# Shorter uncompacted prefix in the GNN edge pipeline (RAW 112 to 80), with matching changes to when the self-loop types of the first typed groups are prepared

A Trainium2 kernel in Tile, reviewed for correctness before it was run.

## The reference

~~~python
import numpy as np
import jax
import jax.numpy as jnp
def _softmax(x, axis=-1):
    return jax.nn.softmax(x, axis=axis)
def _gelu(x):
    return jax.nn.gelu(x, approximate=True)
def _silu(x):
    return jax.nn.silu(x)
def _sigmoid(x):
    return jax.nn.sigmoid(x)
def _layernorm(x, axis=-1, eps=1e-05):
    m = jnp.mean(x, axis=axis, keepdims=True)
    v = jnp.var(x, axis=axis, keepdims=True)
    return (x - m) / jnp.sqrt(v + eps)
def _scatter_add(tgt, idx, src, axis=0):
    return tgt.at[idx].add(src)
def _segment_sum(src, seg, n):
    return jax.ops.segment_sum(src, seg, n)
kernel_name = 'mk_gnn_preln_d1_gnn_r8_06bf6d'
def setup_inputs(seed: int=0):
    np.random.seed(seed)
    _w = jnp.asarray
    def _rec_inputs():
        import jax
        import jax.numpy as jnp
        _gk = jax.random.key(seed)
        x = -0.0003713 + 1 * jax.random.normal(jax.random.fold_in(_gk, 1), (12500, 256), jnp.float32)
        _s = jax.random.randint(jax.random.fold_in(_gk, 2), (100000,), 0, 12500, jnp.int32)
        _d = jax.random.randint(jax.random.fold_in(_gk, 3), (100000,), 0, 12500, jnp.int32)
        _loop = jnp.arange(12500, dtype=jnp.int32)
        src = jnp.concatenate([_s, _d, _loop])
        dst = jnp.concatenate([_d, _s, _loop])
        _o = jnp.argsort(dst, stable=True)
        src = src[_o]
        dst = dst[_o]
        edge_type_8 = jax.random.randint(jax.random.fold_in(_gk, 12), (212500,), 0, 8, jnp.int32)
        return (x, src, dst, edge_type_8)
    x, src, dst, edge_type_8 = _rec_inputs()
    def _L0_gnn_setup():
        import jax, jax.numpy as jnp
        import numpy as np
        N_NODES = 6250
        N_EDGES = 100000
        IN_FEAT = 256
        OUT_FEAT = 256
        NUM_RELS = 8
        ALPHA = 0.5
        key = jax.random.key(seed)
        k1, k2, k3, k4, k5, k6 = jax.random.split(key, 6)
        x = jax.random.normal(k1, (N_NODES, IN_FEAT), dtype=jnp.float32)
        edge_index = jax.random.randint(k2, (2, N_EDGES), 0, N_NODES, dtype=jnp.int64)
        edge_type = jax.random.randint(k3, (N_EDGES,), 0, NUM_RELS, dtype=jnp.int64)
        gain = float(np.sqrt(2.0))
        lim_w = gain * float(np.sqrt(6.0 / (IN_FEAT + OUT_FEAT)))
        weight = jax.random.uniform(k4, (NUM_RELS, IN_FEAT, OUT_FEAT), dtype=jnp.float32, minval=-lim_w, maxval=lim_w)
        loop_weight = jax.random.uniform(k5, (IN_FEAT, OUT_FEAT), dtype=jnp.float32, minval=-lim_w, maxval=lim_w)
        h_bias = jnp.zeros((OUT_FEAT,), dtype=jnp.float32)
        return {'edge_index': edge_index, 'x': x, 'edge_type': edge_type, 'weight': weight, 'h_bias': h_bias, 'loop_weight': loop_weight}
    _L0_gnn_all = _L0_gnn_setup()
    _L0_gnn_in = {k: v for k, v in _L0_gnn_all.items() if k in ('weight', 'h_bias', 'loop_weight')}
    del _L0_gnn_all
    return {'x': x, 'src': src, 'dst': dst, 'edge_type_8': edge_type_8, 'L0_gnn_weight': _L0_gnn_in['weight'], 'L0_gnn_h_bias': _L0_gnn_in['h_bias'], 'L0_gnn_loop_weight': _L0_gnn_in['loop_weight']}
def reference(x, src, dst, edge_type_8, L0_gnn_weight, L0_gnn_h_bias, L0_gnn_loop_weight):
    import jax
    import jax.numpy as jnp
    def _L0_gnn_ref(edge_index, x, edge_type, weight, h_bias, loop_weight):
        import jax, jax.numpy as jnp
        import numpy as np
        N_NODES = 6250
        N_EDGES = 100000
        IN_FEAT = 256
        OUT_FEAT = 256
        NUM_RELS = 8
        ALPHA = 0.5
        num_nodes = x.shape[0]
        src, dst = (edge_index[0], edge_index[1])
        hx = jnp.einsum('ni,rio->rno', x, weight)
        msg = hx[edge_type, src]
        agg = jax.ops.segment_sum(msg, dst, num_segments=num_nodes)
        node_repr = agg * jnp.asarray(ALPHA, x.dtype) ** 0.5
        node_repr = node_repr + h_bias
        loop_message = x @ loop_weight
        node_repr = node_repr + loop_message * jnp.asarray(1.0 - ALPHA, x.dtype) ** 0.5
        return node_repr
    edge_index = jnp.stack([src, dst])
    h = jnp.maximum(_layernorm(x, axis=-1), 0.0)
    x = x + _L0_gnn_ref(edge_index, h, edge_type_8, L0_gnn_weight, L0_gnn_h_bias, L0_gnn_loop_weight)
    return x
_drawn_inputs = setup_inputs
def setup_inputs(seed=0):
    import zlib
    import numpy as np
    out = dict(_drawn_inputs(seed))
    spreads = {'L0_gnn_h_bias': (0.0, 0.31)}
    factors = {}
    for name, (base, spread) in spreads.items():
        noise = np.random.default_rng([zlib.crc32(name.encode()), seed]).standard_normal(out[name].shape)
        drawn = base * np.exp(spread * noise) if base else spread * noise
        out[name] = jnp.asarray(drawn.astype(out[name].dtype))
    for name, factor in factors.items():
        out[name] = (out[name] * factor).astype(out[name].dtype)
    return out
~~~

## The kernel before

This version passed the check below.

Parts that the change does not touch are left out, as marked.

~~~python
import dataclasses
from contextlib import ExitStack
import concourse.bass as bass
import concourse.tile as tile
from concourse import mybir
from concourse.masks import make_identity, make_lower_triangular
from concourse._compat import with_exitstack
F32 = mybir.dt.float32
BF16 = mybir.dt.bfloat16
U8 = mybir.dt.uint8
I32 = mybir.dt.int32
AF = mybir.ActivationFunctionType
ALU = mybir.AluOpType
AX = mybir.AxisListType
PSUM = bass.MemoryType.PSUM
DRAM = bass.MemoryType.DRAM
SYNC_DEP = mybir.DependencyInfo(mybir.DependencyClass.Sync, mybir.DependencyReason.DATA)
DVE = mybir.EngineType.DVE
SP = mybir.EngineType.SP
ACT = mybir.EngineType.Activation
P = 128
EPS = 1e-5
ALPHA = 0.5
XG = 4
EDGES = 271
TURN = 16
RAW = 112
SPAN = TURN * EDGES
BEFORE = 6
WIDE = 312
SHIFT = 6
LASTS = 22
PLACES = 32
TURNS = 256
NEAR = 8
WIN = 22
REACH = ((0, 13), (5, 17))
GROUP = 128
SLOTS = 6
CLEARED = 3
RING = GROUP * SLOTS
MSGS = 66
AHEAD = 64
STARTED = 24
STEEP = 2
NARROW = 170
SLOPE = 5
NEXT = 24
CLOSE = 8
SINGLE = 28
FETCH = 4
SOURCES = 32
BY_SP = (0, 2)
HOLD = 8
FAR = 36
COUNTERS = 4
LANDINGS = 68
QUAD = 4
LEAD = 4
PAIR = 2
LAG = 1
BANKS = 4
DELAY = 6
REST = 3
SOON = 8
BATCH = 4
SHARED = 3
ROWS = 6
FIRST = 4
LATE = 8
PREP = 232
LOADED = 20
EARLY = 44
SETTLE = 4
ROOM = 5
SHARE = 1.15
OVERDUE = 24
REGS = 16
class Plan:
    def __init__(self, N, E):
        U = PAIR * P
        first = RAW * U
        self.NU = NU = -(-E // U) if E <= first else RAW + -(-(E - first) // EDGES)
        self.EU = E - (NU - 1) * U if E <= first else E - first - (NU - RAW - 1) * EDGES
        self.NB = NB = 1 + -(-max(0, NU - RAW) // P)
        self.NT = NU * PAIR - (1 if self.EU <= P else 0)
        self.rate = N / E * EDGES
        s = 6.5 * (E / 4) ** 0.5 + EDGES
        lines = [(U, 0), (EDGES, first - RAW * EDGES)]
        last = (1.05 * EDGES, 1.05 * (first - RAW * EDGES) - 0.05 * E - 0.8 * EDGES + s)
        self.low = [(a * N / E, (b - s) * N / E) for a, b in [*lines, last]]
        self.high = [(a * N / E, (b + s) * N / E) for a, b in lines]
# ... lines 93 to 98 left out
        self.first = [
            max(0, min(int((s - WIN - 2 - b) / a) for a, b in self.high) - 1) if s else 0
            for s in self.starts]
        self.blocks = [
            [k for k in range(1, NB)
             if max(a * (RAW + P * (k - 1)) + b for a, b in self.low) <= e + NEAR
             and max(a * min(NU - 1, RAW + P * k - 1) + b for a, b in self.high) + WIN + LASTS + 2 >= s]
            for s, e in zip(self.starts[::XG], self.starts[XG::XG] + [N])]
        self.typed = min([q for q, b in enumerate(self.blocks) if b], default=len(self.blocks))
        assert XG * self.typed >= SLOTS
def general_path(tc, x, src, dst, etype, bias, out, h32, w, wl, ident):
    nc = tc.nc
    N, D = x.shape
    E = src.shape[0]
    KC = D // P
    R = w.shape[2] // D
    with tc.tile_pool(name="gd", bufs=1, space=DRAM) as gd, \
            tc.tile_pool(name="gc", bufs=1) as gc, \
            tc.tile_pool(name="gs", bufs=1) as gs, \
            tc.tile_pool(name="gp", bufs=1, space=PSUM) as gp:
        hx = gd.tile([N * R, D], F32, name="hx")
        acc = gd.tile([N + P, D], F32, name="gacc")
        before = gc.tile([P, P], F32, name="before")
        make_lower_triangular(nc, before, val=1.0, diag=False)
        spare = gc.tile([P, 1], F32, name="spare")
        nc.gpsimd.iota(spare, pattern=[[0, 1]], base=N, channel_multiplier=1,
                       allow_small_or_imprecise_dtypes=True)
        bias_bc = gc.tile([P, D], F32, name="bias_bc")
# ... lines 127 to 130 left out
        def nodes(d0, n):
            hr = gs.tile([P, D], F32, name="g_hr")
            nc.sync.dma_start(hr[:n], at(h32, d0, n))
            xr = gs.tile([P, D], F32, name="g_xr")
            nc.sync.dma_start(xr[:n], at(x, d0, n))
            pt = gp.tile([P, KC, P], F32, name="g_pt")
            for c in range(KC):
                nc.tensor.transpose(pt[:, c, :n], hr[:n, c * P : (c + 1) * P], ident[:n, :n])
            ht = gs.tile([P, KC, P], F32, name="g_ht")
            nc.vector.tensor_copy(ht[:, :, :n], pt[:, :, :n])
            ph = gp.tile([P, D], F32, name="g_ph")
# ... lines 142 to 146 left out
            hs = gs.tile([P, R, D], F32, name="g_hs")
            for r in range(R):
                pr = gp.tile([P, D], F32, name="g_pr")
# ... lines 150 to 156 left out
        def edges(e0, n):
            column = [[1, n], [1, 1]]
            c = {}
            for name, a in (("s", src), ("d", dst), ("t", etype)):
                i = gs.tile([P, 1], I32, name=f"g_{name}")
                nc.sync.dma_start(i[:n], at(a, e0, n).rearrange("(p q) -> p q", q=1))
                c[name] = gs.tile([P, 1], F32, name=f"g_{name}f")
                nc.vector.tensor_copy(c[name][:n], i[:n])
            row = gs.tile([P, P], I32, name="g_row")
            nc.sync.dma_start(row[:n, :n], at(dst, e0, n).unsqueeze(0).to_broadcast([n, n]))
            same = gs.tile([P, P], F32, name="g_same")
            nc.vector.tensor_copy(same[:n, :n], row[:n, :n])
            nc.vector.tensor_scalar(same[:n, :n], same[:n, :n], c["d"][:n], None, op0=ALU.is_equal)
            earlier = gs.tile([P, P], F32, name="g_earlier")
            nc.vector.tensor_mul(earlier[:n, :n], same[:n, :n], before[:n, :n])
            moved = gs.tile([P, 1], F32, name="g_moved")
            nc.vector.tensor_reduce(moved[:n], earlier[:n, :n], AX.X, ALU.max)
            away = gs.tile([P, 1], F32, name="g_away")
            nc.vector.tensor_sub(away[:n], spare[:n], c["d"][:n])
            nc.vector.tensor_mul(away[:n], away[:n], moved[:n])
            to = gs.tile([P, 1], I32, name="g_to")
            nc.vector.tensor_add(to[:n], away[:n], c["d"][:n])
            of = gs.tile([P, 1], I32, name="g_of")
            nc.vector.scalar_tensor_tensor(
                of[:n], c["s"][:n], float(R), c["t"][:n], op0=ALU.mult, op1=ALU.add)
            m = gs.tile([P, D], F32, name="g_m")
# ... lines 183 to 185 left out
            ps = gp.tile([P, D], F32, name="g_ps")
            nc.tensor.matmul(ps[:n], same[:n, :n], m[:n], start=True, stop=True)
            ss = gs.tile([P, D], F32, name="g_ss")
# ... lines 189 to 211 left out
):
    nc = tc.nc
    N, D = x.shape
    E = src.shape[0]
    R = weight.shape[0]
    KC = D // P
    C = R * WIN
    narrow = R * max(n for _, n in REACH)
    assert all(o + n <= WIN for o, n in REACH)
    assert KC * R * WIN <= 512
    plan = Plan(N, E)
    NT = plan.NT
    U = PAIR * P
    NU = plan.NU
    EU = plan.EU
    NB = plan.NB
    TB, SB = (R - 1).bit_length(), SHIFT
    assert R == 1 << TB and N << (TB + SB) < 1 << 24
    assert RAW <= P and RAW % REGS == 0 and WIDE - U < 1 << SB and SPAN < N and P % TURN == 0 and BEFORE + EDGES < WIDE
    scale = ALPHA**0.5
    loop_scale = (1.0 - ALPHA) ** 0.5
    dram = ctx.enter_context(tc.tile_pool(name="dram", bufs=1, space=DRAM))
    h32 = dram.tile([N, D], F32, name="h32")
    h32_bytes = h32.bitcast(U8).rearrange("n d -> (n d)").unsqueeze(0)
    const = ctx.enter_context(tc.tile_pool(name="const", bufs=1))
    ident = const.tile([P, P], F32, name="ident")
    eps = const.tile([P, 1], F32, name="eps")
    ones = const.tile([P, 1], F32, name="ones")
    w = const.tile([P, KC, R * D], F32, name="w")
    wl = const.tile([P, KC, D], F32, name="wl")
    low = const.tile([P, NB], F32, name="low")
    high = const.tile([P, NB], F32, name="high")
    counts = const.tile([P, NB], F32, name="counts")
    line = const.tile([P, XG * GROUP], F32, name="line")
    ones_b = const.tile([P, P], BF16, name="ones_b")
    zero = const.tile([P, 1], F32, name="zero")
    unused = const.tile([P, D], F32, name="unused")
    steps = const.tile([P, 1], F32, name="steps")
    most = const.tile([P, 1], F32, name="most")
    limit = const.tile([P, 1], F32, name="limit")
    flag = const.tile([1, 1], I32, name="flag")
    NK = -(-N // RING)
    wraps = const.tile([P, NK], F32, name="wraps")
    def row_of(u):
        return (0, u) if u < RAW else (1 + (u - RAW) // P, (u - RAW) % P)
    def place_of(t):
        u, i = divmod(t, PAIR)
# ... lines 259 to 261 left out
    with ExitStack() as main:
        ring = main.enter_context(tc.tile_pool(name="ringp", bufs=1))
        acc = ring.tile([P, KC, R, RING + 2 * WIN], F32, name="acc")
        ep = main.enter_context(tc.tile_pool(name="ep", bufs=1))
        rowp = main.enter_context(tc.tile_pool(name="rowp", bufs=ROWS))
        idx = main.enter_context(tc.tile_pool(name="idx", bufs=2))
        cols = main.enter_context(tc.tile_pool(name="cols", bufs=2))
        small = main.enter_context(tc.tile_pool(name="small", bufs=4))
        msgs = main.enter_context(tc.tile_pool(name="msgs", bufs=MSGS // PAIR))
        ohs = main.enter_context(tc.tile_pool(name="ohs", bufs=2 + LEAD // QUAD))
        early = main.enter_context(tc.tile_pool(name="early", bufs=1))
        marks = main.enter_context(tc.tile_pool(name="marks", bufs=1))
        selves = main.enter_context(tc.tile_pool(name="selves", bufs=SLOTS + 1))
        types = main.enter_context(tc.tile_pool(name="types", bufs=2))
        ps_e = main.enter_context(tc.tile_pool(name="ps_e", bufs=1, space=PSUM))
        banks = [ps_e.tile([P, 512], F32, name=f"ps{i}") for i in range(BANKS)]
        ps_c = main.enter_context(tc.tile_pool(name="ps_c", bufs=1, space=PSUM))
        fixed = ps_c.tile([P, 512], F32, name="fixed")
        iota_f = fixed[:, :C]
        packed = fixed[:, C : C + WIDE].bitcast(I32)
        assert C + WIDE <= 512
        ps_d = main.enter_context(tc.tile_pool(name="ps_d", bufs=1, space=PSUM))
        pt = ps_d.tile([P, 512], F32, name="pt")
        ps_o = main.enter_context(tc.tile_pool(name="ps_o", bufs=1, space=PSUM))
        outs = [ps_o.tile([P, 2, D], F32, name=f"po{i}") for i in range(2)]
        msg, oh, offsets, kind = {}, {}, {}, {}
        firsts, stops, loops, marked, typed, gidx, col = {}, {}, {}, {}, {}, {}, {}
        added, zeroed = {}, {}
        single, fetches = {}, {SP: [], ACT: []}
        counters = [tc.alloc_semaphore(f"rows{i}") for i in range(COUNTERS)]
        fetched, summed = {}, {}
        landings = [tc.alloc_semaphore(f"landed{i}") for i in range(LANDINGS)]
        landed = {}
        state = {"h32": None}
        runs = {}
        def in_run(kind, i, last):
            name, count = runs.get(kind, (None, 0))
            key = f"{kind}{count}"
            if last:
                if name is not None:
                    tc.declare_fence(i.ins, group=key)
                runs[kind] = (None, count + 1)
            else:
                tc.no_tile_sem_insts.add(i.ins.name)
                tc.add_to_no_dep_group(key, i.ins)
                runs[kind] = (key, count)
            return i
        def load_indices(b):
            nat = {name: ep.tile([P, WIDE + 1], I32, name=f"nat_{name}") for name in "std"}
            if b == 0:
# ... lines 312 to 314 left out
                return nat
            rows_ = min(P, NU - RAW - (b - 1) * P)
            first = RAW * U + (b - 1) * P * EDGES
            begins = [first + r * EDGES - BEFORE for r in range(rows_)]
            full = sum(e + WIDE + 1 <= E for e in begins)
            spans = [first + k * SPAN for k in range(-(-rows_ // TURN))]
            nat["spans"] = small.tile([P, 2], I32, name="spans")
# ... lines 322 to 351 left out
        def work_tile(got, name, tag, dtype=F32):
            got[name] = ep.tile(
# ... lines 354 to 357 left out
        def kept_sources(b, got):
            def keep():
                single[b] = idx.tile([P, P], I32, name="single")
# ... lines 361 to 371 left out
        def sources(b, got):
            if b == 0:
                def copy():
                    nc.vector.tensor_copy(work_tile(got, "sf", 2)[:, :U], got["s"][:, :U])
                return [copy, *turned(
                    got, "sf", lambda: gidx.setdefault(b, idx.tile([P, U], I32, name="gidx")))]
# ... lines 378 to 380 left out
            def spans():
                got["from_"] = small.tile([P, 1], F32, name="from_")
                nc.vector.tensor_tensor(got["from_"], got["spans"][:, 0:1], steps, op=ALU.add)
                got["kept"] = small.tile([P, 1], F32, name="kept")
# ... lines 385 to 389 left out
            def stays():
                nc.vector.tensor_scalar(
                    work_tile(got, "stay", 1), got["rise"], 0.0, None, op0=ALU.is_equal)
                firsts[b] = small.tile([P, 1], F32, name="firsts")
# ... lines 394 to 405 left out
            def unpacks():
# ... lines 407 to 409 left out
                nc.vector.tensor_scalar(
                    work_tile(got, "sf", 2)[:, :U], got["from"][:, :U], 0.0, float(N - 1),
                    op0=ALU.max, op1=ALU.min)
                nc.vector.tensor_single_scalar(
                    work_tile(got, "rest", 3, I32)[:, :U], packed[:, :U], (1 << (TB + SB)) - 1,
                    op=ALU.bitwise_and)
            return [rises, spans, stays, shifts, codes, packs, *compacted(got, TB, SB, WIDE), unpacks,
                    *turned(got, "sf", lambda: gidx.setdefault(b, idx.tile([P, U], I32, name="gidx"))),
                    *kept_sources(b, got)]
        def last_edges(b, got):
# ... lines 420 to 441 left out
            def number():
                got["ends"] = small.tile([P, 1], F32, name="number")
                nc.vector.tensor_reduce(got["ends"], got["end"][:, :EDGES], AX.X, ALU.add)
                stops[b] = small.tile([P, 1], F32, name="ends")
                nc.vector.tensor_tensor(stops[b], firsts[b], got["ends"], op=ALU.add)
            def kept():
                nc.vector.tensor_single_scalar(
                    work_tile(got, "kinds", 5, I32)[:, :LASTS], packed[:, :LASTS], 2 * R - 1,
                    op=ALU.bitwise_and)
                loops[b] = small.tile([P, 2, PLACES + LASTS], BF16, name="loops")
                nc.vector.memset(loops[b][:, 0, LASTS:PLACES], 0.0)
                nc.vector.scalar_tensor_tensor(
                    loops[b][:, 0, :LASTS], line[:, :LASTS], got["ends"], got["kinds"][:, :LASTS],
                    op0=ALU.is_lt, op1=ALU.mult)
            def begins():
                at = small.tile([P, LASTS], I32, name="at")
                nc.vector.tensor_scalar(at, line[:, :LASTS], firsts[b], None, op0=ALU.add)
                nc.vector.tensor_single_scalar(at, at, TURNS - 1, op=ALU.bitwise_and)
                nc.vector.tensor_copy(loops[b][:, 0, PLACES:], at)
                nc.vector.tensor_scalar(
                    loops[b][:, 1, :], loops[b][:, 0, :], -1.0, None, op0=ALU.mult)
            return [selves_, ends, moves, codes, packs, number,
                    *compacted(got, TB + 1, (EDGES - 1).bit_length(), EDGES), kept, begins]
        def columns(b, got):
            halves = [(slice(i * P, (i + 1) * P), o, n)
                      for i, (o, n) in enumerate(REACH if b < NB - 1 else ((0, WIN), (0, WIN)))]
            def bases():
                if b == 0:
                    got["first"] = got["d"][:, 0:1]
                else:
                    up = small.tile([P, 1], I32, name="up")
                    nc.vector.tensor_single_scalar(
                        up, got["rest"][:, 0:1], TB, op=ALU.logical_shift_right)
                    got["first"] = small.tile([P, 1], F32, name="first")
                    nc.vector.tensor_tensor(got["first"], up, got["from_"], op=ALU.add)
                got["base"] = small.tile([P, 1], F32, name="base")
                nc.vector.tensor_scalar(
                    got["base"], got["first"], low[:, b : b + 1], high[:, b : b + 1],
                    op0=ALU.max, op1=ALU.min)
            def plain():
                nc.vector.tensor_scalar(
# ... lines 483 to 503 left out
            def plain_sum():
                nc.vector.memset(counts[:, b : b + 1], 0.0)
                nc.vector.tensor_reduce(
                    counts[:RAW, b : b + 1], got["there"][:RAW, :U], AX.X, ALU.add)
            def offs():
                off = small.tile([P, 1], F32, name="off")
                nc.vector.tensor_tensor(off, got["from_"], got["base"], op=ALU.subtract)
                got["add"] = small.tile([P, PAIR], F32, name="add")
# ... lines 512 to 515 left out
            def fits():
                fit = got["fit"] = small.tile([P, 1], F32, name="fit")
# ... lines 518 to 520 left out
                far = small.tile([P, 4], F32, name="far")
# ... lines 522 to 535 left out
            def moved():
                work_tile(got, "col", 2)
                for i, (h, _, _) in enumerate(halves):
                    nc.vector.tensor_scalar(
                        got["col"][:, h], got["rest"][:, h], got["add"][:, i : i + 1], 0.0,
                        op0=ALU.add, op1=ALU.max)
            def to():
                for h, _, n in halves:
# ... lines 544 to 552 left out
            def sum_():
                got["valid"] = small.tile([P, 1], F32, name="valid")
# ... lines 555 to 560 left out
            if b == 0:
                return [
                    *kept_sources(b, got), bases, plain, plain_from, plain_to, plain_typed, plain_final, plain_sum, *turned(
                        got, "col", lambda: col.setdefault(b, cols.tile([P, U], F32, name="cols")))]
            return [bases, offs, fits, there, moved, to, final, valid, sum_, all_,
                    *turned(got, "col", lambda: col.setdefault(b, cols.tile([P, U], F32, name="cols")))]
        def places(b, got):
            def wraps_():
                got["wrapped"] = small.tile([P, NK], F32, name="wrapped")
                nc.vector.tensor_scalar(
                    got["wrapped"], wraps, got["base"][:, 0:1], None, op0=ALU.is_lt)
            def turns():
                got["turns"] = small.tile([P, 1], F32, name="turns")
                nc.vector.tensor_reduce(got["turns"], got["wrapped"], AX.X, ALU.add)
            def position():
                got["pos"] = small.tile([P, 1], F32, name="pos")
# ... lines 577 to 581 left out
            def keep():
                place[b] = small.tile([1, P], I32, name="offs")
                nc.vector.tensor_copy(place[b], pt[0:1, :P])
            return [wraps_, turns, position, lambda: shared(turn, [(2, keep)], wait=SETTLE)]
        def verdict(got):
            def count():
                got["count"] = small.tile([P, 1], F32, name="count")
# ... lines 589 to 606 left out
        def advance(t):
            if active:
                at, f, _ = active[0]
                if t is None and writes:
                    writes.pop(0)[2]()
                elif (t is None or at <= t) and not writes:
                    active.pop(0)
                    f()
                    if not active:
                        done["free"] = done["tile"] + ROOM
                return
            for k, (first, then, ready, at, of_step) in enumerate(jobs):
                if ready() and (t is None or max(at, done["free"]) <= t):
                    jobs.pop(k)
                    first()
                    active.extend((done["tile"] + d, f, of_step) for d, f in then)
                    return
        def step():
            while held():
                advance(None)
            done["step"] = True
            background.pop(0)[1]()
            done["step"] = False
        def held():
            return any(j[-1] for j in active) or any(j[-1] for j in jobs)
        def prepare(b):
            got = {}
# ... lines 634 to 646 left out
        def moments(rows_, n, then, begun=None):
            if not bunch:
                bunch.append(small.tile([P, 2 * BATCH, 6], F32, name="stats") if begun is None else begun)
# ... lines 650 to 671 left out
        def close():
            if not bunch:
                return []
            stats, parts = bunch[0], bunch[1:]
# ... lines 676 to 679 left out
            both = small.tile([P, 2 * BATCH, 3], F32, name="both")
            nc.vector.tensor_tensor(both[:, :k, :], halves[:, :, 0, :], halves[:, :, 1, :], op=ALU.add)
            spread = small.tile([P, 2 * BATCH], F32, name="spread")
# ... lines 683 to 687 left out
            rstd = small.tile([P, 2 * BATCH], F32, name="rstd")
            nc.scalar.activation(rstd[:, :k], spread[:, :k], AF.Sqrt, bias=eps, scale=1.0 / D)
            shift = small.tile([P, 2 * BATCH], F32, name="shift")
            def after():
# ... lines 692 to 697 left out
                for _, _, then in parts:
                    if then is not None:
                        then()
            return [after]
        xts = {}
        def load_rows(i):
            if i < len(pieces):
                _, k, n = pieces[i]
                xts[i] = rowp.tile([P, XG, D], F32, tag="rows", name="xt")
# ... lines 707 to 714 left out
        def room(t):
            both = msgs.tile([P, PAIR, D], F32, name="msg")
            for i in range(PAIR):
                msg[t + i] = both[:, i, :]
        def single_rows(t):
            return (t % SINGLE == SINGLE - 1 and t + 2 * NEAR < NT
                    and state["h32"] is not None and t // QUAD * QUAD >= state["h32"] + LATE + AHEAD)
        def begin_fetch(t):
            if t not in msg:
                room(t - t % PAIR)
            fetched[t] = len(fetched)
# ... lines 726 to 730 left out
        def gather(t):
            if t % PAIR == 0 and t not in msg:
                room(t)
            if t % QUAD:
                kind[t] = kind[t - 1]
            else:
                kind[t] = "h" if state["h32"] is not None and t >= state["h32"] + LATE else "x"
            table = {"h": h32, "x": x}[kind[t]]
            b, i, u = place_of(t)
            if single_rows(t) and t not in fetched and t - done["tile"] >= FAR:
                begin_fetch(t)
            if t in fetched:
# ... lines 743 to 752 left out
            if "unit" in latest:
                tc.add_manual_dep(
                    i.ins, latest["unit"], SYNC_DEP, reason="no faster than the sums")
        def goal(t):
            lead = max(NEXT, AHEAD - max(0, t - NARROW) // SLOPE)
            lead = min(lead, max(CLOSE, (NT - t) // SLOPE))
            return min(t + lead + 1, STARTED + STEEP * (t // PAIR * PAIR))
        def load_sources(t, r0, engine):
# ... lines 761 to 767 left out
            def fetch_row(i, v):
# ... lines 769 to 773 left out
                if i == 0 and k >= COUNTERS:
                    tc.add_manual_dep(
# ... lines 776 to 783 left out
        def onehots(t):
            n = min(QUAD, NT - t)
            o = ohs.tile([P, QUAD // PAIR, PAIR, C], F32, tag="oh", name="oh")
# ... lines 787 to 808 left out
        def edge_sums(t):
# ... lines 810 to 817 left out
            end = t == NT - 1 or i == PAIR - 1
            free = added.get(t // PAIR - BANKS)
            if i == 0 and free is not None and latest["pe"] is not None:
                tc.add_manual_dep(latest["pe"], free.name, SYNC_DEP, reason="bank is free")
            if i == 0 and latest["pe"] is not None:
                tc.add_manual_dep(latest["pe"], made[t], SYNC_DEP, reason="one-hots are made")
# ... lines 824 to 848 left out
        def add_sums(u, ps):
            empty = []
            for g in range(1, plan.NG):
                if plan.first[g] == u:
                    while plan.first[g] and (g, "slot") not in zeroed:
                        advance(None)
                    empty += [zeroed.pop(k) for k in [k for k in zeroed if k[0] == g]]
            a = acc[:, :, :, bass.ds(offsets.pop(u), WIN)]
            a = dataclasses.replace(a, dep_tracking_offset=order)
            ps = ps.rearrange("p c (d r) -> p c r d", r=R)
            i = nc.vector.tensor_tensor(a, a, ps, op=ALU.add)
            added[u] = i.ins
            for j in empty:
                tc.add_manual_dep(i.ins, j.name, SYNC_DEP, reason="columns are empty")
        def clear(g):
            s0 = g % SLOTS * GROUP
            a = acc[:, :, :, s0 : s0 + GROUP].rearrange("p c r d -> p (c r) d")
            i = nc.scalar.activation(a, zero.unsqueeze(2).to_broadcast([P, KC * R, GROUP]), AF.Copy)
            zeroed[g, "slot"] = i.ins
        def turn_nodes(g, pool):
            n = plan.ends[g] - plan.starts[g]
# ... lines 870 to 875 left out
            def keep():
                got["self", g] = pool.tile([P, KC, GROUP], F32, name="self_t")
                nc.vector.tensor_copy(got["self", g][:, :, :n], pst[:, :, :n])
            return turn, keep, pst
        def begin(g):
            n = plan.ends[g] - plan.starts[g]
            q, k = divmod(g, XG)
            turn, keep, pst = turn_nodes(g, selves)
            s0 = g % SLOTS * GROUP
            def own(r):
                of = typed[q][:, k * GROUP : k * GROUP + n].unsqueeze(1).to_broadcast([P, KC, n])
                i = nc.vector.scalar_tensor_tensor(
                    acc[:, :, r, s0 : s0 + n], of, float(r + 1), pst[:, :, :n],
                    op0=ALU.is_equal, op1=ALU.mult)
                in_run("own", i, r == R - 1)
                if r == R - 1:
                    zeroed[g, "slot"] = i.ins
            def write():
                for r in range(R):
                    writes.append((g, 0.42, lambda r=r: own(r)))
            shared(turn, [(2, write), (2, keep)], lambda: q in typed)
        def mark(q):
            while any(b not in loops for b in plan.blocks[q]):
                step()
            marked[q] = []
            for k, b in enumerate(plan.blocks[q]):
                m = marks.tile([P, 2, XG * GROUP], BF16, tag=f"mark{k}", name="mark")
                for i, edge in enumerate((firsts[b], stops[b])):
                    in_run("marks", nc.vector.tensor_scalar(
                        m[:, i, :], line, edge, float(-plan.starts[XG * q]),
                        op0=ALU.subtract, op1=ALU.is_ge), b == plan.blocks[q][-1] and i == 1)
                marked[q].append((b, m))
        def find_types(q):
            def find():
                parts = [(b, m, i) for b, m in marked.pop(q) for i in range(2)]
                for b, m, i in parts:
                    in_run("types", nc.tensor.matmul(
                        pt[: PLACES + LASTS], loops[b][:, i, :], m[:, i, :],
                        start=(b, m, i) == parts[0], stop=(b, m, i) == parts[-1]),
                        (b, m, i) == parts[-1])
            def kinds_of():
                of = marks.tile([P, 2, XG * GROUP], BF16, tag="mark0", name="of")
# ... lines 918 to 928 left out
            def types_of():
                typed[q] = types.tile([P, XG * GROUP], BF16, name="types")
# ... lines 931 to 933 left out
        def load_groups(name, table, q):
# ... lines 935 to 938 left out
            rows_ = got[name, q] = rowp.tile([P, XG, D], F32, tag="rows", name=f"{name}r")
# ... lines 940 to 962 left out
        def wrap(g):
            i = nc.vector.tensor_add(
                acc[:, :, :, 0:WIN], acc[:, :, :, 0:WIN], acc[:, :, :, RING : RING + WIN])
            tc.add_manual_dep(i.ins, added[plan.last[g]].name, SYNC_DEP, reason="sums complete")
            nc.vector.memset(acc[:, :, :, RING : RING + WIN], 0.0)
        def group_work(g):
            d0, n = plan.starts[g], plan.ends[g] - plan.starts[g]
            s0 = g % SLOTS * GROUP
            first_dep = [True]
            def product(r, c):
                if (r, c) == (R, 0):
                    got["out", g] = outs[g % 2][:, 0, :]
                if r == R:
                    while ("self", g) not in got:
                        advance(None)
                    lhs, rhs = got["self", g][:, c, :n], wl[:, c, :]
# ... lines 979 to 982 left out
                latest["pe"] = in_run(
                    "loops" if r == R else "products", i, r >= R - 1 and c == KC - 1).ins
                if (r, c) == (R, 0) and g < 2:
                    tc.add_manual_dep(i.ins, done["bias"], SYNC_DEP, reason="one engine at a time")
                if r < R and first_dep[0]:
                    first_dep[0] = False
                    tc.add_manual_dep(i.ins, added[plan.last[g]].name, SYNC_DEP, reason="sums complete")
            def finish():
                q, k = divmod(g, XG)
                rows_ = got["x", q]
                nc.vector.tensor_add(rows_[:n, k, :], rows_[:n, k, :], outs[g % 2][:n, 1, :])
                nc.vector.tensor_add(rows_[:n, k, :], rows_[:n, k, :], got["out", g][:n])
                if XG * (q + 1) >= plan.NG:
                    nc.sync.dma_start(out[d0 : d0 + n], rows_[:n, k, :])
                elif k == XG - 1:
                    first = plan.starts[XG * q]
                    nc.sync.dma_start(
                        out[first : d0 + n].rearrange("(k p) d -> p k d", p=P), rows_)
                b = g + SLOTS
                q, k = divmod(b, XG)
                if b < plan.NG:
                    if q < plan.typed:
                        clear(b)
                    else:
                        begin(b)
                if q + 1 >= plan.typed and XG * (q + 1) < plan.NG:
                    if k == XG // 4:
                        load_groups("h", h32, q + 1)
                    if k == XG - 2:
                        mark(q + 1)
                    if k == XG - 1:
                        find_types(q + 1)
            def last():
                done["late"].append((done["tile"] + REST, finish))
            work = []
            for r in [R, *range(R)]:
                for c in range(KC):
                    work.append((0.55, lambda r=r, c=c: product(r, c)))
            work.append((0.0, last))
            return work
        with tc.manual_schedule():
            load = prepare(0)
            load[0]()
            for i in range(ROWS - 2):
                load_rows(i)
            make_identity(nc, ident)
            iota_i = marks.tile([P, XG * GROUP], I32, tag="mark0", name="iota_i")
            nc.gpsimd.iota(iota_i, pattern=[[1, XG * GROUP]], base=0, channel_multiplier=0)
            tid = small.tile([P, NB], I32, name="tid")
            nc.gpsimd.iota(tid[:, 0:1], pattern=[[0, 1]], base=0, channel_multiplier=1)
            nc.gpsimd.iota(tid[:, 1:], pattern=[[P, NB - 1]], base=RAW, channel_multiplier=1)
            for k in range(NK):
                nc.gpsimd.memset(wraps[:, k : k + 1], (k + 1) * RING - 0.5)
# ... lines 1036 to 1045 left out
            for bound, lines in ((low, plan.low), (high, plan.high)):
                whole = small.tile([P, NB], I32, name="whole")
                f = small.tile([P, NB], F32, name="bound_f")
                nc.vector.tensor_scalar(f, tid, *lines[0], op0=ALU.mult, op1=ALU.add)
                for a, b in lines[1:]:
                    other = small.tile([P, NB], F32, name="bound_o")
                    nc.vector.tensor_scalar(other, tid, a, b, op0=ALU.mult, op1=ALU.add)
                    nc.vector.tensor_max(f, f, other)
                nc.vector.tensor_scalar(
                    whole, f, 0.0, float(max(0, N - WIN)), op0=ALU.max, op1=ALU.min)
                nc.vector.tensor_copy(bound, whole)
            turn = small.tile([P, 1], I32, name="turn")
# ... lines 1058 to 1072 left out
            background += [(4 * (g - CLEARED), lambda g=g: clear(g))
                           for g in range(CLEARED, min(SLOTS, plan.NG))]
            def load_weights():
                bias_in = got["bias"] = rowp.tile([P, XG, D], F32, tag="rows", name="biasr")[:, 0, :]
# ... lines 1077 to 1096 left out
            def blocks_ahead(t):
                for b in range(1, NB):
                    if t == max(0, PAIR * (RAW + P * (b - 1)) - PREP):
                        for k, f in enumerate(prepare(b)):
                            background.append((t + ((LOADED if b > 1 else EARLY) + k if k else 0), f))
# ... lines 1102 to 1111 left out
            def begin_batch(t):
                ts = raw(t, 2 * BATCH)
                if len(ts) == 2 * BATCH and not begun:
                    begun[t] = small.tile([P, 2 * BATCH, 6], F32, name="stats")
# ... lines 1116 to 1131 left out
            for t in range(0, 2 * BATCH, BATCH):
                after += batch(t)
                while len(after) > 1:
                    after.pop(0)()
            for t in range(0, min(NT, LEAD + 1), QUAD):
                onehots(t)
            for t in range(NT):
                done["tile"] = t
                if t + FAR >= gathered and single_rows(t + FAR):
                    begin_fetch(t + FAR)
                while gathered < min(NT, goal(t)):
                    gather(gathered)
                    gathered += 1
# ... lines 1145 to 1177 left out
                ps = edge_sums(t)
                while late and late[0][0] <= t:
                    late.pop(0)[1]()
                    credit -= 0.83
                advance(t)
                while writes and credit > 0:
                    _, cost, f = writes.pop(0)
                    credit -= cost
                    f()
                if active:
                    advance(t)
                if not active:
                    advance(t)
                while (background and background[0][0] <= t and not held()
                       and (credit > 0 or background[0][0] <= t - OVERDUE)):
                    step()
                    credit -= 0.65
                budget = total = 0.0
                for _, until, c, _ in queue:
                    total += c
                    budget = max(budget, total / max(1, until - t) + 1e-9)
                while queue and (budget > 0 and t >= queue[0][0] or t >= queue[0][1]):
                    _, _, c, f = queue.pop(0)
                    budget -= c
                    f()
                if t % PAIR == PAIR - 1 or t == NT - 1:
                    waiting.append((t // PAIR, ps))
                while waiting and (len(waiting) > LAG or t == NT - 1):
                    u, ps = waiting.pop(0)
                    add_sums(u, ps)
                    while (next_group < plan.NG and plan.last[next_group] <= u
                           and (done["weights"] or (NT <= 400 and done["norm"] == len(pieces)))):
                        g = next_group
                        while background and NT <= 400:
                            step()
                        until = PAIR * (plan.first[g + SLOTS] - 3) - REST if g + SLOTS < plan.NG else NT - 1
                        ready = t + max(0, min(DELAY, NT - 1 - t - 2 * DELAY))
                        if g >= plan.NG - SOON:
                            ready = min(ready, t + 1)
                        until = max(ready, min(until, ready + int(GROUP / plan.rate * PAIR)))
                        if g >= plan.NG - SOON:
                            until = min(until, ready + DELAY)
                        if g and g % SLOTS == 0:
                            wrap(g)
                        work = [] if g else group_ahead(0)
# ... lines 1223 to 1227 left out
                        next_group += 1
            while background:
                step()
            while held():
                advance(None)
            state["general"] = nc.values_load(flag[0:1, 0:1], min_val=0, max_val=1)
            while queue or late:
                if late:
                    late.pop(0)[1]()
# ... lines 1237 to 1240 left out
_INS = ['x', 'src', 'dst', 'edge_type_8', 'L0_gnn_weight', 'L0_gnn_h_bias', 'L0_gnn_loop_weight']
def kernel(**inputs):
# ... lines 1243 to 1249 left out
    for name in _INS:
        a = _np.ascontiguousarray(inputs[name])
        arrays[f"in_{name}_dram"] = a
        args.append(nc.dram_tensor(f"in_{name}_dram", a.shape, _mybir.dt.from_np(a.dtype), kind="ExternalInput").ap())
    shape = tuple(inputs["x"].shape)
    args.append(nc.dram_tensor("out_0_dram", shape, _mybir.dt.float32, kind="ExternalOutput").ap())
# ... lines 1256 to 1260 left out
~~~

## The change

The first RAW units are processed as plain 256-edge units with self-loops included. Later units cover 271 sorted edges, and their self-loops are taken out and added through per-node types. Cutting RAW to 80 moves more of the graph onto the denser path and drops the tile count from 1581 to 1578. The first typed quad of groups therefore comes one quad earlier, so its h rows are loaded at the first `finish` that can do it. `mark` now waits until a block's loop list is fully built, which a new `listed` set records.

~~~diff
--- before.py
+++ after.py
@@ -23,9 +23,9 @@
 ALPHA = 0.5
 XG = 4
 EDGES = 271
 TURN = 16
-RAW = 112
+RAW = 80
 SPAN = TURN * EDGES
 BEFORE = 6
 WIDE = 312
 SHIFT = 6
@@ -285,9 +285,9 @@
         ps_o = main.enter_context(tc.tile_pool(name="ps_o", bufs=1, space=PSUM))
         outs = [ps_o.tile([P, 2, D], F32, name=f"po{i}") for i in range(2)]
         msg, oh, offsets, kind = {}, {}, {}, {}
         firsts, stops, loops, marked, typed, gidx, col = {}, {}, {}, {}, {}, {}, {}
-        added, zeroed = {}, {}
+        added, zeroed, listed = {}, {}, set()
         single, fetches = {}, {SP: [], ACT: []}
         counters = [tc.alloc_semaphore(f"rows{i}") for i in range(COUNTERS)]
         fetched, summed = {}, {}
         landings = [tc.alloc_semaphore(f"landed{i}") for i in range(LANDINGS)]
@@ -459,8 +459,9 @@
                 nc.vector.tensor_single_scalar(at, at, TURNS - 1, op=ALU.bitwise_and)
                 nc.vector.tensor_copy(loops[b][:, 0, PLACES:], at)
                 nc.vector.tensor_scalar(
                     loops[b][:, 1, :], loops[b][:, 0, :], -1.0, None, op0=ALU.mult)
+                listed.add(b)
             return [selves_, ends, moves, codes, packs, number,
                     *compacted(got, TB + 1, (EDGES - 1).bit_length(), EDGES), kept, begins]
         def columns(b, got):
             halves = [(slice(i * P, (i + 1) * P), o, n)
@@ -894,9 +895,9 @@
                 for r in range(R):
                     writes.append((g, 0.42, lambda r=r: own(r)))
             shared(turn, [(2, write), (2, keep)], lambda: q in typed)
         def mark(q):
-            while any(b not in loops for b in plan.blocks[q]):
+            while any(b not in listed for b in plan.blocks[q]):
                 step()
             marked[q] = []
             for k, b in enumerate(plan.blocks[q]):
                 m = marks.tile([P, 2, XG * GROUP], BF16, tag=f"mark{k}", name="mark")
@@ -1005,9 +1006,9 @@
                         clear(b)
                     else:
                         begin(b)
                 if q + 1 >= plan.typed and XG * (q + 1) < plan.NG:
-                    if k == XG // 4:
+                    if k == max(XG // 4, SLOTS - XG * q):
                         load_groups("h", h32, q + 1)
                     if k == XG - 2:
                         mark(q + 1)
                     if k == XG - 1:
~~~

## The check

The check is the build for the chip, then a run in the instruction-level simulator with its race detector on. The run must end, and the outputs must be finite and agree with the reference within bounds. The ways it can end:

A. it passes
B. a data race: two accesses to the same memory (SBUF, PSUM or DRAM) that nothing orders, a PSUM bank conflict among them
C. a semaphore race: a wait that different increments can meet, or an increment or clear that is not ordered with a wait and can change what the wait sees
D. deadlock or hang: instructions wait on each other for ever, whether the build finds the cycle, the simulator stops, or the run times out
E. NaN or inf turns up in an output or on the way
F. wrong values: finite, but they differ from the reference by more than the check allows
G. a read of memory that was never written or still holds another tile's data, or an access out of bounds
H. the build refuses the kernel: no space, an operand or instruction that the hardware rules do not allow, or a check of the builder such as low-precision accumulation
I. the chip stops the program with an error

## The review, before the run

**Plan numbers.** N=12500, E=212500, U=256.
- With RAW=80, `first` is 20480 and NU = 80 + ceil(192020/271) = 789. EU=152, NB=7 and NT=1578.
- The asserts hold: 80 ≤ 128, 80 % 16 = 0, and 80 is even, so no QUAD of tiles straddles blocks 0 and 1.
- The last block has 69 rows, 68 of them full and one partial. Before it had 39 rows, 38 full and one partial, so the same kind of tail is exercised.
- The final `onehots` call has n=2 (one whole pair) where it was n=1.

**First typed quad.** s ≈ 1769, so the low bound of unit 80 is (20480−1769)/17 ≈ 1100.
- This exceeds 1024+NEAR and is below 1536+NEAR, so `typed` becomes 2 (it was 3).
- `assert XG * self.typed >= SLOTS` gives 8 ≥ 6.
- `blocks[2]` and `blocks[3]` contain only block 1, because block 2's low bound is about 3141.

**`finish` sequence.** `b = g + SLOTS` starts at 6, which is q=1, k=2.
- The old test `k == XG // 4` would never fire for quad 2, and `begin(8)` would lack its h rows.
- The new `max(XG // 4, SLOTS - XG * q)` is 2 for q=1 and 1 for every q ≥ 2. Each quad from 2 on is loaded exactly once.
- g=0 clears 6, loads h for quad 2 and marks 2. g=1 clears 7 and calls `find_types(2)`. g=2 calls `begin(8)`. The order is right.

**`mark` against `loops`.** `loops[b]` is set in `kept`, one step before `begins` writes the place columns and the negated copy.
- `find_types` reads all of `loops[b][:, i, :]`. The old wait could stop with half the tile unwritten, and forced stepping now happens early.
- `listed.add(b)` comes after the last write in `begins`, so this is closed. `step()` also drains held jobs before each step.
- `background` cannot be empty there. Block 1 is queued at t=0, since max(0, 160−232)=0.

**Deadlines.** `plan.first[6]` is 41, so `clear(6)` must be emitted by about t=84. That bound is the same as in the passing version.
- `mark(2)` in that same `finish` therefore forces block 1 through `last_edges` before gather(160), which `goal` reaches at t≈96.
- Sources must precede `last_edges`, because `number` reads `firsts[b]`. So `gidx[1]` and `single[1]` exist in time.
- Columns are needed near t=156, and places already by t=128. The 48 steps are dated from t=44 up to about t=91, so even plus OVERDUE 24 they end near 115.

**Ring columns.** `plan.first[8]` is about 58, so `(8,"slot")` is needed near t=116–119.
- `add_sums` loops on `advance(None)`. The pending `find` job, then `turn`, then `writes` (drained while `keep` is still active) all make progress, so it terminates.
- `own(8)` overwrites slot 2 after group 2's products, which wait on `added[plan.last[2]]`. The "columns are empty" dependency orders the next sums.

**Buffers.** `rows` has six slots. Around g=3 the live tiles are x0, x1, h1, h2 and h3, which is five.
- `selves` has seven slots and needs about six. `types` has two.
- `mark0` is reused by `of` after the matmuls that read the marks. `mark(3)` comes at finish(4), after group 8 had to be typed.
- `firsts`, `ends` and `loops` have four buffers each.

**h32 reads.** The quad-2 load now happens in the `finish` of group 0, well earlier than before. Group work requires `done["weights"]`. The alternative clause, `done["norm"] == len(pieces)`, suggests that weights follow the full normalisation, so rows 1024–1535 should be written. The code that sets `done["weights"]` is not shown.

**Values.** Nodes below about 1204 keep their loops as raw edges and get type 0 in quad 2. Later nodes get theirs from the lists. The old version had the same straddle in quad 3. `counts[:RAW]` follows the constant.

**Least trust.** The earlier block 1 deadline, together with the early h32 read, since the lines of `gather` that use the indices are not shown.

Chances: A 0.74, B 0.05, C 0.02, D 0.06, E 0.02, F 0.04, G 0.05, H 0.02, I 0.00.
Forecast: A

## The result

The version passed the check. It also gave the right result on a Trainium2 chip.

## An earlier try

An earlier version of this change read memory that it had not written, or went out of bounds:

~~~text
RuntimeError: Attempt to read data for sbuf tensor loops_1829 (id: 314) accessed memory that's partially uninitialized
~~~

From that version to this one:

~~~diff
--- before.py
+++ after.py
@@ -280,19 +280,19 @@
         iota_f = fixed[:, :C]
         packed = fixed[:, C : C + WIDE].bitcast(I32)
         assert C + WIDE <= 512
         ps_d = main.enter_context(tc.tile_pool(name="ps_d", bufs=1, space=PSUM))
         pt = ps_d.tile([P, 512], F32, name="pt")
         ps_o = main.enter_context(tc.tile_pool(name="ps_o", bufs=1, space=PSUM))
         outs = [ps_o.tile([P, 2, D], F32, name=f"po{i}") for i in range(2)]
         msg, oh, offsets, kind = {}, {}, {}, {}
         firsts, stops, loops, marked, typed, gidx, col = {}, {}, {}, {}, {}, {}, {}
-        added, zeroed = {}, {}
+        added, zeroed, listed = {}, {}, set()
         single, fetches = {}, {SP: [], ACT: []}
         counters = [tc.alloc_semaphore(f"rows{i}") for i in range(COUNTERS)]
         fetched, summed = {}, {}
         landings = [tc.alloc_semaphore(f"landed{i}") for i in range(LANDINGS)]
         landed = {}
         state = {"h32": None}
         runs = {}
         def in_run(kind, i, last):
             name, count = runs.get(kind, (None, 0))
@@ -454,18 +454,19 @@
                     loops[b][:, 0, :LASTS], line[:, :LASTS], got["ends"], got["kinds"][:, :LASTS],
                     op0=ALU.is_lt, op1=ALU.mult)
             def begins():
                 at = small.tile([P, LASTS], I32, name="at")
                 nc.vector.tensor_scalar(at, line[:, :LASTS], firsts[b], None, op0=ALU.add)
                 nc.vector.tensor_single_scalar(at, at, TURNS - 1, op=ALU.bitwise_and)
                 nc.vector.tensor_copy(loops[b][:, 0, PLACES:], at)
                 nc.vector.tensor_scalar(
                     loops[b][:, 1, :], loops[b][:, 0, :], -1.0, None, op0=ALU.mult)
+                listed.add(b)
             return [selves_, ends, moves, codes, packs, number,
                     *compacted(got, TB + 1, (EDGES - 1).bit_length(), EDGES), kept, begins]
         def columns(b, got):
             halves = [(slice(i * P, (i + 1) * P), o, n)
                       for i, (o, n) in enumerate(REACH if b < NB - 1 else ((0, WIN), (0, WIN)))]
             def bases():
                 if b == 0:
                     got["first"] = got["d"][:, 0:1]
                 else:
@@ -889,19 +890,19 @@
                     op0=ALU.is_equal, op1=ALU.mult)
                 in_run("own", i, r == R - 1)
                 if r == R - 1:
                     zeroed[g, "slot"] = i.ins
             def write():
                 for r in range(R):
                     writes.append((g, 0.42, lambda r=r: own(r)))
             shared(turn, [(2, write), (2, keep)], lambda: q in typed)
         def mark(q):
-            while any(b not in loops for b in plan.blocks[q]):
+            while any(b not in listed for b in plan.blocks[q]):
                 step()
             marked[q] = []
             for k, b in enumerate(plan.blocks[q]):
                 m = marks.tile([P, 2, XG * GROUP], BF16, tag=f"mark{k}", name="mark")
                 for i, edge in enumerate((firsts[b], stops[b])):
                     in_run("marks", nc.vector.tensor_scalar(
                         m[:, i, :], line, edge, float(-plan.starts[XG * q]),
                         op0=ALU.subtract, op1=ALU.is_ge), b == plan.blocks[q][-1] and i == 1)
                 marked[q].append((b, m))
~~~

## Which parts matter

Each of these was run through the same check:

- the change without its part at lines 27 to 27 (from `RAW = 112`) of the kernel before: passed the check
- the change without its part at lines 463 to 463 (from `return [selves_, ends, moves, codes, packs, number,`) of the kernel before: was refused by the build ("IndexError: pop from empty list /   line 1180, in kernel_body: late.pop(0)[1]() /   line 1012, in finish: mark(q + 1)")

## Why

**The list that `find_types` reads.** This place is decided by a run. `last_edges` returns its steps ending in `kept, begins`. `kept` creates `loops[b]` and writes only `[:, 0, :PLACES]`, which is 32 of the 2 × 54 = 108 elements in each partition. `begins` writes the other 76: `nc.vector.tensor_copy(loops[b][:, 0, PLACES:], at)`, then the negated row `loops[b][:, 1, :]`.

The old guard, `while any(b not in loops for b in plan.blocks[q])`, can therefore stop between those two steps. The earlier try differed from this version only in the `listed` parts, and it failed on a read: `sbuf tensor loops_1829 ... partially uninitialized`. Among the printed lines, the reader that fits is the matmul in `find()`, which takes all of `loops[b][:, i, :]` for both `i`.

**Why the shorter prefix brought it out.** The first typed quad moved from 3 to 2, so the first `mark` moved from the `finish` of group 4 to that of group 0. Block 1 is still queued at t = 0 in both versions, with its steps after the first dated `EARLY + k`.

An early `mark` has to force those steps ahead of their dates. When it stopped after `kept`, `begins` could stay in `background` until its own date or later, under `background[0][0] <= t`. `find_types(q + 1)` comes at the next group's `finish` and could be emitted first. The kernel before had the same weak guard and passed, as a later `mark` can find the list already complete.

**Why the new guard holds and ends.** `listed.add(b)` follows the last write in `begins`, so every write to the list is emitted before `mark` returns. It ends because `begins` itself is one of the steps in `background`. With the part holding `listed.add(b)` left out, the build stopped with `IndexError: pop from empty list`, under `mark(q + 1)`. This fits `background.pop(0)` running dry, though the innermost frame is not printed.

**The load of the h rows.** `finish` starts at b = 6, which is q = 1, k = 2. The old test, `k == XG // 4`, asks for k = 1, so no printed call would load quad 2. The new `max(XG // 4, SLOTS - XG * q)` gives 2 for q = 1 and 1 for every later q, so each quad from 2 on is loaded once. Leaving out this part alone was not run.

At `RAW = 112` the expression changes nothing: q + 1 = 2 is below `plan.typed` = 3, and later quads still get 1. The run with `RAW = 112` and the other parts kept passed, which agrees.

**Sizes.** `RAW = 80` meets `RAW <= P and RAW % REGS == 0`. It gives NU = 789 and NT = 1578; NB is 7, as it was before. `assert XG * self.typed >= SLOTS` holds as 8 ≥ 6. A smaller prefix with `typed` = 1 would give 4 and trip that assert (not run).

**Ring columns.** `own(r)` for group 8 records `zeroed[g, "slot"]`. `add_sums` waits in emission for that entry and adds the "columns are empty" dependency.

**Not settled.** The code that orders the earlier h32 load after the normalisation is not printed in full, nor are the lines of `gather` that need block 1's indices sooner. The passing check and its race detector cover them only as a whole. No timing is shown, so whether the shorter prefix gains speed is open.

## On a chip

The version also gave the right result on a Trainium2 chip, so a simulator pass leaves little open here about the values. Whether other DMA and engine timings would keep the earlier h32 load safe rests on orderings in lines that are not printed; the race detector reported nothing in the simulated run.

## The review in hindsight

The forecast of A was right. The deciding step was "`loops[b]` is set in `kept`, one step before `begins` writes the place columns and the negated copy", followed by the check that `listed.add(b)` stands after the last write. This is the fault that made the earlier try fail, worked out before the run from the code and the description of the change. The walk through b = 6, q = 1, k = 2 likewise gave a concrete reason for the changed load condition.

Two statements were loose. "Half the tile unwritten" understates it: after `kept`, 32 of 108 elements per partition are written and 76 are not. "`background` cannot be empty there. Block 1 is queued at t=0" shows only that the list is not empty at the start. What makes the loop in `mark` end is that `begins`, the step that sets the flag, is itself in `background`. The version without that part failed in the build with `pop from empty list`, which fits that list running dry.

The review placed its least trust in the block 1 deadline and the early h32 read. Both held in the run.

## What to carry to other kernels

When a change makes a consumer run earlier, look at every "is it ready" test on its path and ask whether the flag is set when the object is created or after its last write. A flag set at creation can pass for as long as the consumer comes late, and fail once it comes sooner. For a loop that forces queued work until a flag appears, check that the step which sets the flag is in that queue. When the first trip of a schedule moves, work out by hand which index values it really visits, since a test for one fixed value may never fire.
